# A change to a kernel

A Trainium2 kernel in Tile for eight cores. Each change is traced through the code before it is run; then its result is given, and at the end why.

## The inputs

From the reference program:

~~~python
kernel_name = 'mk_conv_preact_d2_conv_nhwc256_r2_291665'
_drawn_inputs = setup_float32
def setup_float32(seed: int=0):
    np.random.seed(seed)
    _w = jnp.asarray
    def _rec_inputs():
        import jax
        import jax.numpy as jnp
        _gk = jax.random.key(0)
        x = 7.22e-05 + 1 * jax.random.normal(jax.random.fold_in(_gk, 1), (32, 32, 32, 128), jnp.float32)
        return x
    x = _rec_inputs()
    def _L0_conv_setup():
        import jax, jax.numpy as jnp
        import numpy as np
        B, V, H, CIN, S = (32, 32, 32, 128, 128)
        key = jax.random.key(0)
        k1, k2 = jax.random.split(key)
        x = jax.random.normal(k1, (B, V, H, CIN), dtype=jnp.float32)
        accumulators = jax.random.uniform(k2, (V, H, CIN, S), dtype=jnp.float32, minval=0.1, maxval=1.1)
        return {'x': x, 'accumulators': accumulators}
    _L0_conv_all = _L0_conv_setup()
    _L0_conv_in = {k: v for k, v in _L0_conv_all.items() if k in ('accumulators',)}
    del _L0_conv_all
    def _L1_conv_setup():
        import jax, jax.numpy as jnp
        import numpy as np
        NEG_SLOPE = 0.01
        LN_EPS = 1e-05
        L2_EPS = 1e-12
        key = jax.random.key(0)
        ks = jax.random.split(key, 8)
        B, T, N, C = (16, 32, 32, 128)
        local_feat = jax.random.normal(ks[0], (B, T, N, C), dtype=jnp.float32)
        global_feat = jax.random.normal(ks[1], (B, C), dtype=jnp.float32)
        pos = jax.random.normal(ks[2], (B, T * N, 3), dtype=jnp.float32)
        adj_w = jax.random.normal(ks[3], (C, C), dtype=jnp.float32) * (1.0 / np.sqrt(C))
        affine_w = jax.random.normal(ks[4], (C, C), dtype=jnp.float32) * np.sqrt(2.0 / C)
        affine_b = jnp.zeros((C,), dtype=jnp.float32)
        ln_g = jnp.ones((C,), dtype=jnp.float32)
        ln_b = jnp.zeros((C,), dtype=jnp.float32)
        return {'local_feat': local_feat, 'global_feat': global_feat, 'pos': pos, 'adj_w': adj_w, 'affine_w': affine_w, 'affine_b': affine_b, 'ln_g': ln_g, 'ln_b': ln_b}
    _L1_conv_all = _L1_conv_setup()
    _L1_conv_in = {k: v for k, v in _L1_conv_all.items() if k in ('global_feat', 'pos', 'adj_w', 'affine_w', 'affine_b', 'ln_g', 'ln_b')}
    del _L1_conv_all
    return {'x': x, 'L0_conv_accumulators': _L0_conv_in['accumulators'], 'L1_conv_global_feat': _L1_conv_in['global_feat'], 'L1_conv_pos': _L1_conv_in['pos'], 'L1_conv_adj_w': _L1_conv_in['adj_w'], 'L1_conv_affine_w': _L1_conv_in['affine_w'], 'L1_conv_affine_b': _L1_conv_in['affine_b'], 'L1_conv_ln_g': _L1_conv_in['ln_g'], 'L1_conv_ln_b': _L1_conv_in['ln_b']}
def setup_float32(seed=0):
    import zlib
    import numpy as np
    out = dict(_drawn_inputs(seed))
    spreads = {'L1_conv_affine_b': (0.0, 0.1), 'L1_conv_ln_g': (1.0, 0.2), 'L1_conv_ln_b': (0.0, 0.1)}
    factors = {}
    for name, (base, spread) in spreads.items():
        noise = np.random.default_rng([zlib.crc32(name.encode()), seed]).standard_normal(out[name].shape)
        drawn = base * np.exp(spread * noise) if base else spread * noise
        out[name] = jnp.asarray(drawn.astype(out[name].dtype))
    for name, factor in factors.items():
        out[name] = (out[name] * factor).astype(out[name].dtype)
    return out
def setup_inputs():
    return {k: jnp.asarray(v).astype(jnp.bfloat16) for k, v in setup_float32(0).items()}
~~~

## The kernel

This version passes the check below. Parts that the changes do not touch are left out, as marked.

~~~python
import numpy as np
from concourse import mybir
import concourse.bass as bass
from concourse.libnrt import PhysicalAddress
from concourse.replica_groups import get_dma_mask_from_physical, logical_to_physical_core_id
BF = mybir.dt.bfloat16
F = mybir.dt.float32
ALU = mybir.AluOpType
ACT = mybir.ActivationFunctionType
AX = mybir.AxisListType
ENG = mybir.EngineType
G8 = [list(range(8))]
RB = 14.667662567
CB = 2.0 ** -8
LN2 = 0.6931471805599453
def input_shard_spec():
    a = ("core_a", "core_b", "hbm")
    return {
        "x": (None, a, None, None),
        "L0_conv_accumulators": (a, None, None, None),
    }
def kernel(tc, ins, outs):
# ... lines 23 to 25 left out
    out_d = outs[0][:, :, :, :].rearrange("b h w c -> (b h w) c")
    pid = nc.sync.partition_id()
    nc.scalar.preload_act_table_set("natural_log_exp_and_others")
    from contextlib import ExitStack
    es = ExitStack()
    with es:
        const = es.enter_context(tc.sbuf_pool(name="const", bufs=1))
        main = es.enter_context(tc.sbuf_pool(name="main", bufs=1))
        work = es.enter_context(tc.sbuf_pool(name="work", bufs=2))
        gpool = es.enter_context(tc.sbuf_pool(name="gpool", bufs=3))
        epool = es.enter_context(tc.sbuf_pool(name="epool", bufs=4))
        xt = main.tile([128, 32, 128], BF, name="xt")
        xv = x_d.rearrange("b v h c -> (b v) h c")
        for k in range(4):
            nc.sync.dma_start(out=xt[:, 8 * k:8 * k + 8, :], in_=xv[:, 8 * k:8 * k + 8, :])
        accv = acc_d.rearrange("v (q two) (k j) s -> (two k) v q (j s)", two=2, j=2)
        acc = [main.tile([128, 4, 4, 256], BF, name="acc%d" % i) for i in range(4)]
        W = const.tile([128, 128], BF, name="W")
        Aw = const.tile([128, 128], BF, name="Aw")
        vecs = const.tile([128, 3, 128], BF, name="vecs")
        bcol = const.tile([128, 1], BF, name="bcol")
        nc.sync.dma_start(out=bcol[:], in_=ins["L1_conv_affine_b"][:].rearrange("(d o) -> d o", o=1))
        nc.sync.dma_start(out=W[:], in_=ins["L1_conv_adj_w"][:, :])
        nc.sync.dma_start(out=Aw[:], in_=ins["L1_conv_affine_w"][:, :])
        for i, n in enumerate(("L1_conv_ln_g", "L1_conv_ln_b")):
            nc.sync.dma_start(out=vecs[:, i + 1, :], in_=ins[n][:].partition_broadcast(128))
        def load_acc(i, v):
            return nc.sync.dma_start(out=acc[i][:, v], in_=accv[:, v, 4 * i:4 * i + 4])
        for v in range(4):
            load_acc(0, v)
        def block_ones(t, cols, step_p, step_c, width, val):
            nc.gpsimd.memset(t, val)
            nc.gpsimd.affine_select(out=t, in_=t, compare_op=ALU.is_ge, fill=0.0, base=0,
                                    pattern=[[-step_c, cols]], channel_multiplier=step_p)
            nc.gpsimd.affine_select(out=t, in_=t, compare_op=ALU.is_ge, fill=0.0, base=width - 1,
                                    pattern=[[step_c, cols]], channel_multiplier=-step_p)
        bsel = const.tile([128, 32], BF, name="bsel")
        block_ones(bsel[:], 32, 1, 4, 4, 2.0 ** -12)
        ident = const.tile([128, 128], BF, name="ident")
# ... lines 65 to 67 left out
        bselT = const.tile([32, 128], F, name="bselT")
# ... lines 69 to 73 left out
        cen = const.tile([128, 128], BF, name="cen")
# ... lines 75 to 77 left out
        gavg = const.tile([128, 32, 4], F, name="gavg")
# ... lines 79 to 83 left out
        onesf = const.tile([128, 1], F, name="onesf")
        nc.gpsimd.memset(onesf[:], 1.0)
        ones = const.tile([128, 1], BF, name="ones")
        nc.gpsimd.memset(ones[:], 1.0)
        epsb = const.tile([128, 1], F, name="epsb")
        nc.gpsimd.memset(epsb[:], 1e-5)
        rnb = const.tile([128, 1], F, name="rnb")
        rnbx = const.tile([128, 1], F, name="rnbx")
        nc.gpsimd.memset(rnbx[:], RB)
        sb_ = const.tile([128, 1], F, name="sb_")
        nc.gpsimd.memset(sb_[:], -12 * LN2)
        esel = const.tile([128, 32, 64], BF, name="esel")
        nid = const.tile([128, 32], BF, name="nid")
        nc.gpsimd.tensor_scalar(nid[:], ident[:, 0:32], -1.0, None, op0=ALU.mult)
        nc.gpsimd.tensor_copy(esel[:], nid[:].rearrange("p (h o) -> p h o", o=1).broadcast_to([128, 32, 64]))
        e_t = [main.tile([128, 4, 4, 33], BF, name="e%d" % i) for i in range(3)]
        for t in e_t:
            nc.gpsimd.memset(t[:, :, :, 32:33], 1.0)
        rhs2 = const.tile([128, 256], BF, name="rhs2")
        bcB = const.tile([128, 4, 128], BF, name="bcB")
        hs = [main.tile([128, 8, 128], BF, name="hs%d" % i) for i in range(2)]
        cb = const.tile([128, 1], F, name="cb")
        nc.gpsimd.memset(cb[:], CB)
        zt = const.tile([128, 128], BF, name="zt")
        nc.vector.memset(zt[:], 0.0)
        def warm(pool, n, **kw):
            d = pool.tile([128, 512], F, name="warm", **kw)
            for _ in range(n):
                nc.tensor.matmul(d[:], lhsT=zt[:, 0:128], rhs=zt.rearrange("p (o f) -> p o f", o=1).broadcast_to([128, 4, 128]), start=True, stop=True, skip_group_check=True)
        mxs = [const.tile([128, 128], BF, name="mx%d" % i) for i in range(2)]
        mTs = [const.tile([128, 128], BF, name="mT%d" % i) for i in range(2)]
        for t in mxs:
            nc.gpsimd.memset(t[:], 0.0)
        MR = [slice(0, 8), slice(8, 32)]
        x2 = main.tile([128, 32, 128], BF, name="x2")
        xs = x2
        def xs_scale(ch, a=0, b=8):
            sl = slice(8 * ch + a, 8 * ch + b)
            nc.vector.tensor_tensor(xs[:, sl, :], xt[:, sl, :], ssx[:, 0:1, :].broadcast_to([128, b - a, 128]), op=ALU.mult)
        def xs_shift(ch, a=0, b=8):
            sl = slice(8 * ch + a, 8 * ch + b)
            nc.vector.tensor_tensor(xs[:, sl, :], xs[:, sl, :], ssx[:, 1:2, :].broadcast_to([128, b - a, 128]), op=ALU.add)
        ps0 = ExitStack()
        ps = ps0.enter_context(tc.psum_pool(name="psL0", bufs=2))
        flag = const.tile([1, 1], mybir.dt.int32, name="flag")
        wr = const.tile([128, 1], F, name="wr")
        def bound():
            sb = [const.tile([128, 128], BF, name="wm%d" % i) for i in range(2)]
            prev = W
            for i in range(3):
                wp = ps.tile([128, 128], F, name="wp%d" % i, tag="pt")
                nc.tensor.matmul(wp[:], lhsT=prev[:], rhs=prev[:], start=True, stop=True)
                if i < 2:
                    nc.vector.tensor_scalar(sb[i][:], wp[:], 1e4, -1e4, op0=ALU.min, op1=ALU.max)
                    prev = sb[i]
            ws = const.tile([128, 128], F, name="ws")
            nc.scalar.activation(ws[:], wp[:], ACT.Square, accum_out=wr[:])
        def bound_flag():
            wt = ps.tile([128, 1], F, name="wt", tag="pt")
            nc.tensor.matmul(wt[:], lhsT=onesf[:].broadcast_to([128, 128]), rhs=wr[:], start=True, stop=True)
            nc.vector.tensor_scalar(flag[:], wt[0:1, :], 2.4 ** 16, None, op0=ALU.is_le)
            nc.vector.tensor_scalar(rnb[:], wt[:], 2.4 ** 16, RB + 40.0, op0=ALU.is_le, op1=ALU.mult)
            nc.vector.tensor_scalar(rnb[:], rnb[:], -40.0, None, op0=ALU.add)
        def weights():
            wc = ps.tile([128, 2, 512], F, name="wc", tag="pt")
            nc.tensor.matmul(wc[:, 0, 0:128], lhsT=Aw[:], rhs=cen[:], start=True, stop=True)
            nc.tensor.matmul(wc[:, 1, 0:128], lhsT=bcol[:].broadcast_to([128, 128]), rhs=cen[:], start=True, stop=True)
            nc.scalar.copy(rhs2[:, 0:128], wc[:, 0, 0:128])
            nc.scalar.activation(bcB[:, 0, :], wc[:, 1, 0:128], ACT.Identity, bias=cb[:])
            for i in range(1, 4):
                nc.gpsimd.tensor_copy(bcB[:, i, :], bcB[:, 0, :])
            nc.gpsimd.tensor_copy(rhs2[:, 128:256], W[:])
        with tc.manual_schedule(engines={ENG.PE, ENG.DVE}):
            warm(ps, 6, tag="yp")
            s1 = ps.tile([32, 2, 128], F, name="s1", tag="R")
            s2 = ps.tile([32, 2, 128], F, name="s2", tag="R")
            xm = main.tile([128, 32, 32], BF, name="xm")
            xm1 = acc[3].rearrange("p a b c -> p (a b c)")[:, 0:2048].rearrange("p (h g i) -> p h g i", h=32, g=32)
            for k in range(4):
                xk = xt[:, 8 * k:8 * k + 8, :]
                x2k = x2[:, 8 * k:8 * k + 8, :]
                nc.vector.tensor_tensor(x2k, xk, xk, op=ALU.mult)
                for h in range(8):
                    f = dict(start=(k == 0 and h == 0), stop=(k == 3 and h == 7), skip_group_check=True)
                    nc.tensor.matmul(s1[:, 0], lhsT=bsel[:], rhs=xt[:, 8 * k + h], **f)
                for h in range(8):
                    f = dict(start=(k == 0 and h == 0), stop=(k == 3 and h == 7), skip_group_check=True)
                    nc.tensor.matmul(s2[:, 0], lhsT=bsel[:], rhs=x2[:, 8 * k + h], **f)
            for k in range(2):
                xk = xt[:, 16 * k:16 * k + 16, :].rearrange("p h (g i) -> p (h g) i", i=4)
                xmk = xm1[:, 16 * k:16 * k + 16].rearrange("p h g i -> p (h g) i")
                nc.vector.tensor_tensor(xmk, xk[:, :, 0:2], xk[:, :, 2:4], op=ALU.max)
            st = const.tile([32, 64], F, name="st")
# ... lines 177 to 181 left out
            sg = const.tile([32, 8, 64], F, name="sg")
# ... lines 183 to 185 left out
            def xm_(k):
                xmk = xm1[:, 16 * k:16 * k + 16].rearrange("p h g i -> p (h g) i")
                nc.vector.tensor_tensor(xm[:, 16 * k:16 * k + 16].rearrange("p h g -> p (h g)"), xmk[:, :, 0], xmk[:, :, 1], op=ALU.max)
            mv = const.tile([32, 64], F, name="mv")
            red = nc.vector.tensor_reduce(mv[:], sg.rearrange("b r f -> b f r"), axis=AX.X, op=ALU.add)
            ss = const.tile([32, 64], F, name="ss")
            tmp = const.tile([32, 32], F, name="tmp")
# ... lines 193 to 199 left out
            sse = ps.tile([128, 64], F, name="sse", tag="yp")
            nc.tensor.matmul(sse[:], lhsT=bselT[:], rhs=ss[:], start=True, stop=True)
            xm_(1)
            for k in range(4, 16):
                d = load_acc(k // 4, k % 4)
                tc.add_manual_dep(d.ins, red.ins.name, mybir.DependencyInfo(mybir.DependencyClass.Sync, mybir.DependencyReason.DATA))
            warm(ps, 4, tag="pt")
            ssc = const.tile([128, 2, 32], BF, name="ssc")
            nc.vector.tensor_copy(ssc[:], sse.rearrange("p (t g) -> p t g", t=2))
            ssx = const.tile([128, 2, 128], BF, name="ssx")
            nc.vector.tensor_copy(ssx.rearrange("p t (g i) -> p (t g) i", i=4),
                                  ssc.rearrange("p t (g i) -> p (t g) i", i=1).broadcast_to([128, 64, 4]))
            def m_part(i):
                x_ = xm[:, MR[i], :]
                n = MR[i].stop - MR[i].start
                nc.vector.tensor_tensor(x_, x_, ssc[:, 0:1, :].broadcast_to([128, n, 32]), op=ALU.mult)
                nc.vector.tensor_tensor(x_, x_, ssc[:, 1:2, :].broadcast_to([128, n, 32]), op=ALU.add)
                nc.vector.tensor_reduce(mxs[i][:, MR[i]], x_, axis=AX.X, op=ALU.max)
                mtp = ps.tile([128, 128], BF, name="mtp%d" % i, tag="R")
                nc.tensor.transpose(mtp[:], mxs[i][:], ident[:])
                return mtp
# ... lines 221 to 225 left out
        Y = main.tile([128, 4, 8, 128], BF, name="Y")
        x1 = [main.tile([128, 8, 128], BF, name="x1_%d" % i) for i in range(4)]
        bst = main.tile([128, 4, 4, 6], F, name="bst")
        def bn(b, ch):
            nc.vector.bn_stats(bst[:, b, ch, :], Y[:, ch].rearrange("p r (b f) -> p r b f", b=4)[:, :, b, :])
        with tc.collective(replica_groups=G8, shared_outs=[Y[:]], sems=4) as cc, ps0:
            def l0_exp(u):
                ch, u2 = divmod(u, 2)
                et = e_t[u % 3]
                yp = ps.tile([128, 2, 2, 128], F, name="yp")
# ... lines 236 to 244 left out
            def l0_out(u):
                ch, u2 = divmod(u, 2)
                et = e_t[u % 3]
                pt = ps.tile([128, 2, 512], F, name="pt")
                for q in range(2):
                    for v in range(4):
                        sl0 = (4 * q + v) * 33
                        for j in range(2):
                            for ab in range(2):
                                nc.tensor.matmul(pt[:, ab, sl0:sl0 + 33],
                                                 lhsT=acc[ch][64 * ab:64 * ab + 64, v, 2 * u2 + q, 128 * j:128 * j + 128],
                                                 rhs=et[64 * ab:64 * ab + 64, 2 * q + j, v, :],
                                                 start=(j == 0), stop=(j == 1), skip_group_check=True)
                R = ps.tile([128, 4, 128], F, name="R")
                for hh in range(4):
                    h = 4 * u + hh
                    nc.tensor.matmul(R[:, hh], lhsT=xt[:, h, :], rhs=ident[:], start=(hh == 0), stop=False, skip_group_check=True)
                    nc.tensor.matmul(R[:, hh], lhsT=ident[:, h:h + 1].broadcast_to([128, 128]), rhs=mTs[min(ch, 1)][:], start=False, stop=True, skip_group_check=True)
                L = work.tile([128, 4, 4, 33], F, name="L")
                nc.scalar.activation(L.rearrange("p (q a) v b -> p a q (v b)", a=2), pt[:, :, 0:264].rearrange("p a (q f) -> p a q f", q=2), ACT.Ln)
                T = work.tile([128, 4, 4, 32], F, name="T")
                (nc.vector if u >= 6 else nc.gpsimd).tensor_tensor(T.rearrange("p h v b -> p (h v) b"), L.rearrange("p h v b -> p (h v) b")[:, :, 0:32],
                                        L.rearrange("p h v b -> p (h v) b")[:, :, 32:33].broadcast_to([128, 16, 32]), op=ALU.subtract)
                xo = x1[ch].rearrange("p s (b v j) -> p j v (s b)", b=4, v=4)[:, 4 * u2:4 * u2 + 4]
                nc.vector.tensor_tensor(xo, T[:], R.rearrange("p h (b v) -> p h v b", v=4), op=ALU.add)
                if u2 == 1:
                    inc = cc.remote_dma_broadcast_einops(Y[:, ch], x1[ch][:], remote_sem=cc.sems[ch], rearrange="R P S F -> S P R F")
                    incs.append(inc)
            incs = []
            def arrived(ch):
                cc.wait_inc(cc.sems[ch], incs[ch], acquire=[Y[:, ch]])
# ... lines 276 to 303 left out
                warm(ps, 15, tag="yp")
                arrived(2)
                bn(0, 2)
                bn(1, 2)
                for b in (2, 3):
                    bn(b, 1)
                bn(2, 2)
                arrived(3)
                bn(0, 3)
        gat = [[(main.tile([128, 8, w], BF, name="gat%d_%d" % (i, c)), c) for c in range(0, 512, w)] for i, w in enumerate([512] * 6 + [256] * 2)]
        gats = [t[:] for l in gat for t, _ in l]
        obs = [main.tile([128, 4, 128], BF, name="ob%d" % i) for i in range(8)]
        gm = const.tile([128, 4, 4], F, name="gm")
        m2 = const.tile([128, 4, 2], F, name="m2")
        bag = const.tile([128, 4, 2], F, name="bag")
        nmr = const.tile([128, 4], F, name="nmr")
        with tc.collective(replica_groups=G8, shared_outs=gats, sems=12) as cc, \
                tc.psum_pool(name="psS", bufs=3, reuse_waits="tile") as psS, \
                tc.psum_pool(name="psU", bufs=2, reuse_waits="tile") as psU, \
                tc.psum_pool(name="psM", bufs=3, reuse_waits="tile") as psM:
            def gn_a(b0, b1):
                n = b1 - b0
                for b in range(b0, b1):
                    nc.vector.bn_aggr(bag[:, b], bst[:, b])
                a = slice(b0, b1)
                if n == 1:
                    nc.vector.scalar_tensor_tensor(bag[:, b0, 1:2], bag[:, b0, 0:1], bag[:, b0, 0:1], bag[:, b0, 1:2], op0=ALU.mult, op1=ALU.add)
                else:
                    nc.vector.tensor_tensor(m2[:, a, 0], bag[:, a, 0], bag[:, a, 0], op=ALU.mult)
                    nc.vector.tensor_tensor(bag[:, a, 1], m2[:, a, 0], bag[:, a, 1], op=ALU.add)
            def gn_b(b0, b1):
                n = b1 - b0
                a = slice(b0, b1)
                gp = psM.tile([128, n, 2], F, name="gp", tag="misc")
                nc.tensor.matmul(gp.rearrange("p b t -> p (b t)"), lhsT=gavg.rearrange("p a b -> p (a b)"),
                                 rhs=bag[:, a, :].rearrange("p b t -> p (b t)"), start=True, stop=True)
                return gp
            def gn_d(b0, b1, gp):
                n = b1 - b0
                a = slice(b0, b1)
                nc.vector.tensor_copy(gm[:, a, 0:2], gp[:])
                if n == 1:
                    nc.vector.scalar_tensor_tensor(gm[:, a, 2], gm[:, a, 0], gm[:, b0, 0:1], gm[:, a, 1], op0=ALU.mult, op1=ALU.subtract)
                else:
                    nc.vector.tensor_tensor(gm[:, a, 2], gm[:, a, 0], gm[:, a, 0], op=ALU.mult)
                    nc.vector.tensor_tensor(gm[:, a, 2], gm[:, a, 2], gm[:, a, 1], op=ALU.subtract)
                nc.vector.tensor_scalar(gm[:, a, 2], gm[:, a, 2], 0.0, -1.0, op0=ALU.min, op1=ALU.mult)
                nc.scalar.activation(gm[:, a, 3], gm[:, a, 2], ACT.Ln, bias=epsb[:])
                nc.scalar.activation(gm[:, a, 3], gm[:, a, 3], ACT.Exp, scale=-0.5)
            def gn_c(b0, b1):
                a = slice(b0, b1)
                nc.vector.scalar_tensor_tensor(nmr[:, a], gm[:, a, 0], -1.0, gm[:, a, 3], op0=ALU.mult, op1=ALU.mult)
            st_ = [dict() for _ in range(4)]
            def pro_g(b):
                g = gpool.tile([128, 4, 8, 32], BF, name="g")
                nc.vector.tensor_scalar(g[:], Y.rearrange("p a r (b f) -> p a r b f", b=4)[:, :, :, b, :],
                                        gm[:, b, 3:4], nmr[:, b:b + 1], op0=ALU.mult, op1=ALU.add)
                gf = g.rearrange("p a r f -> p (a r f)")
                g2 = work.tile([128, 1024], BF, name="g2")
                if b == 0:
                    nc.vector.tensor_tensor(g2[:, 0:640], gf[:, 0:640], gf[:, 0:640], op=ALU.mult)
                    nc.scalar.activation(g2[:, 640:1024], gf[:, 640:1024], ACT.Square)
                else:
                    nc.vector.tensor_tensor(g2[:, 0:512], gf[:, 0:512], gf[:, 0:512], op=ALU.mult)
                    nc.gpsimd.tensor_tensor(g2[:, 512:1024], gf[:, 512:1024], gf[:, 512:1024], op=ALU.mult)
                q = work.tile([128, 8, 128], BF, name="q")
                qn = work.tile([128, 8, 128], BF, name="qn")
                st_[b].update(gf=gf, g2=g2, q=q, qn=qn, qf=qn.rearrange("d i f -> d (i f)").rearrange("d (ch rv j) -> d j rv ch", ch=4, j=8))
            def pro_x(b):
                xc = main.tile([128, 1024], BF, name="xc%d" % b)
                for ch in range(4):
                    nc.gpsimd.tensor_copy(xc.rearrange("p (r v ch j) -> p ch r v j", ch=4, v=4, j=8)[:, ch],
                                          Y[:, ch].rearrange("p r (b v j) -> p r b v j", b=4, v=4)[:, :, b])
                st_[b].update(xc=xc)
            def pro_nq(b):
                nq = psM.tile([128, 8], F, name="nq", tag="misc")
                g2 = st_[b]["g2"]
                for i in range(8):
                    nc.tensor.matmul(nq[:, i:i + 1], lhsT=g2[:, 128 * i:128 * i + 128], rhs=ones[:], start=True, stop=True, skip_group_check=True)
                st_[b].update(nq=nq)
            def pro_rn(b):
                rn = work.tile([128, 8], F, name="rn")
                rnh = const.tile([128, 8], BF, name="rnh") if b == 0 else None
                nc.vector.tensor_scalar(rn[:], st_[b]["nq"][:], 1e-24, None, op0=ALU.max)
                nc.scalar.activation(rn[:], rn[:], ACT.Ln, scale=2.0 ** 40)
                if b == 0:
                    nc.scalar.activation(rnh[:], rn[:], ACT.Exp, scale=-0.5, bias=rnb[:])
                nc.scalar.activation(rn[:], rn[:], ACT.Exp, scale=-0.5, bias=rnb[:])
                st_[b].update(rn=rn, rnh=rnh)
            def pro_n(b):
                pro_nq(b)
                pro_rn(b)
            def h_mm(b, a, t):
                gf = st_[b]["gf"]
                for k in range(4):
                    i = 4 * a + k
                    nc.tensor.matmul(t[:, k], lhsT=gf[:, 128 * i:128 * i + 128], rhs=rhs2[:, 0:128], start=True, stop=True, skip_group_check=True)
            def h_evac(b, a, t):
                nc.vector.tensor_tensor(hs[b % 2][:, 4 * a:4 * a + 4, 0:128], t, bcB[:], op=ALU.add)
            def pro_h(b, a):
                t = psM.tile([128, 4, 128], F, name="hp", tag="misc")
                h_mm(b, a, t)
                h_evac(b, a, t[:])
            def pro_qm(b, a):
                t = psM.tile([128, 4, 128], F, name="qp", tag="misc")
                gf = st_[b]["gf"]
                for k in range(4):
                    i = 4 * a + k
                    nc.tensor.matmul(t[:, k], lhsT=gf[:, 128 * i:128 * i + 128], rhs=W[:], start=True, stop=True, skip_group_check=True)
                nc.vector.tensor_tensor(st_[b]["q"][:, 4 * a:4 * a + 4, :], t[:],
                                        st_[b]["rn"][:, 4 * a:4 * a + 4].rearrange("p (i o) -> p i o", o=1).broadcast_to([128, 4, 128]), op=ALU.mult)
            def pro_q(b):
                qT = psM.tile([128, 8, 128], BF, name="qT", tag="misc")
                for i in range(8):
                    nc.tensor.transpose(qT[:, i], st_[b]["q"][:, i], ident[:])
                nc.vector.tensor_copy(st_[b]["qn"][:], qT[:])
            def pro_first():
                b = 0
                s0 = st_[0]
                ht = [psU.tile([128, 4, 128], F, name="ht%d" % a, tag="u") for a in range(2)]
                q0 = [psS.tile([128, 512], F, name="q%d" % a, tag="S") for a in range(2)]
                def q_mm(a):
                    nc.tensor.matmul(q0[a][:], lhsT=W[:], rhs=s0["gf"][:, 512 * a:512 * a + 512], start=True, stop=True)
                    nc.scalar.copy(s0["q"].rearrange("p i f -> p (i f)")[:, 512 * a:512 * a + 512], q0[a][:])
                h_mm(b, 0, ht[0])
# ... lines 429 to 441 left out
                rB = psM.tile([128, 8, 128], BF, name="rB", tag="misc")
# ... lines 443 to 446 left out
                for a in range(2):
                    h = slice(4 * a, 4 * a + 4)
                    nc.vector.tensor_tensor(s0["qn"][:, h], s0["q"][:, h], rB[:, h], op=ALU.mult)
                gn_c(1, 4)
            us, Es = {}, {}
            def core_s(k):
                un, i = divmod(k, 8)
                b, hf = divmod(un, 2)
                S = psS.tile([128, 512], F, name="S")
                nc.tensor.matmul(S[:], lhsT=st_[b]["gf"][:, 128 * i:128 * i + 128], rhs=st_[b]["qf"][:, 4 * hf:4 * hf + 4], start=True, stop=True)
                E = epool.tile([128, 512], BF, name="E")
                nc.scalar.activation(E[:], S[:], ACT.Exp, scale=st_[b]["rn"][:, i:i + 1])
                Es[k] = E
            def core_av(k):
                un, i = divmod(k, 8)
                if i == 0:
                    us[un] = psU.tile([128, 4, 128], F, name="u")
                u, E = us[un], Es.pop(k)
                for jj in range(4):
                    nc.tensor.matmul(u[:, jj], lhsT=E[:, 128 * jj:128 * jj + 128], rhs=hs[(un // 2) % 2][:, i, :],
                                     start=(i == 0 and jj == 0), stop=(i == 7), skip_group_check=True)
            ts_ = {}
            def post_a(un):
                u = us.pop(un)
                sm = work.tile([128, 2, 4], F, name="sm")
                ust = work.tile([128, 4, 6], F, name="ust")
                uag = work.tile([128, 4, 2], F, name="uag")
                for jj in range(4):
                    nc.vector.bn_stats(ust[:, jj], u[:, jj])
                for jj in range(4):
                    nc.vector.bn_aggr(uag[:, jj], ust[:, jj])
                nc.vector.scalar_tensor_tensor(sm[:, 0], uag[:, :, 0], 1e-5 / CB ** 2, uag[:, :, 0], op0=ALU.mult, op1=ALU.mult)
                nc.vector.tensor_tensor(sm[:, 0], uag[:, :, 1], sm[:, 0], op=ALU.add)
                nc.scalar.activation(sm[:, 1], sm[:, 0], ACT.Ln, scale=2.0 ** -24)
                nc.scalar.activation(sm[:, 1], sm[:, 1], ACT.Exp, scale=-0.5, bias=sb_[:])
                ts_[un] = (u, uag, sm)
            def post_t(un):
                u, uag, sm = ts_[un]
                t = work.tile([128, 4, 128], BF, name="t")
                nc.vector.tensor_tensor(sm[:, 0], uag[:, :, 0], sm[:, 1], op=ALU.mult)
                nc.vector.tensor_tensor(t[:], u[:], sm[:, 1].rearrange("p (c o) -> p c o", o=1).broadcast_to([128, 4, 128]), op=ALU.mult)
                nc.gpsimd.tensor_tensor(t[:], t[:], sm[:, 0].rearrange("p (c o) -> p c o", o=1).broadcast_to([128, 4, 128]), op=ALU.subtract)
                ts_[un] = t
            def post_p(un):
                t = ts_[un]
                e = nc.gpsimd if un < 4 else nc.vector
                e.tensor_tensor(t[:], t[:], vecs[:, 1:2, :].broadcast_to([128, 4, 128]), op=ALU.mult)
                e.tensor_tensor(t[:], t[:], vecs[:, 2:3, :].broadcast_to([128, 4, 128]), op=ALU.add)
            def post_b(un):
                b, hf = divmod(un, 2)
                t = ts_.pop(un)
                t2 = work.tile([128, 4, 128], BF, name="t2")
                nc.vector.scalar_tensor_tensor(t2[:], t[:], 0.01, t[:], op0=ALU.mult, op1=ALU.max)
                ym = psM.tile([128, 4, 128], BF, name="ym", tag="misc")
                for jj in range(4):
                    nc.tensor.transpose(ym[:, jj], st_[b]["xc"].rearrange("p (t j) -> p j t", j=8)[:, 4 * hf + jj], ident[:])
                nc.vector.tensor_tensor(obs[un][:], t2[:], ym[:], op=ALU.add)
            def send(un, cols=(0, 512), sems=None, groups=((1, 2, 3, 4, 5, 6, 7),), last=False):
                b, hf = divmod(un, 2)
                c0, c1 = cols
                sems = sems or [un]
                obf = obs[un].rearrange("p j c -> p (j c)")[:, c0:c1]
                gt = next(t for t, c in gat[un] if c == c0)
                for arm in tc.SwitchCoreId([ENG.Pool], n=128):
                    r = arm.logical % 8
                    root = arm.logical - r
                    d = logical_to_physical_core_id(root, 0)
                    if r == 0:
                        if un == 0:
                            cc.wait_entry_barrier(synchronizes=gats)
                        for sem, grp in zip(sems, groups):
                            n_inc = sum(bin(get_dma_mask_from_physical(logical_to_physical_core_id(root + k, 0), d)).count("1") for k in grp)
                            cc.wait_inc(cc.sems[sem], n_inc, acquire=[gt[:, grp[0]:grp[-1] + 1]])
                    else:
                        dst = PhysicalAddress.from_phys(d)
                        sem = next(s_ for s_, grp in zip(sems, groups) if r in grp)
                        cc.remote_dma(gt[:, r], obf, remote_sem=cc.sems[sem], pid=dst.pnc, routing_id=dst.rid,
                                      dma_engine_mask=get_dma_mask_from_physical(arm.pa.phys, d), local_sem=cc.sems[11])
                        if last:
                            n_loc = 10 * bin(get_dma_mask_from_physical(arm.pa.phys, d)).count("1")
                            cc.wait_inc(cc.sems[11], n_loc, acquire_for_writing=[t_[:] for t_ in obs], block_collective=True)
                ov = out_d.rearrange("(r b p f) c -> p r b (f c)", r=8, b=4, f=8)[:, :, b, 512 * hf + c0:512 * hf + c1]
                nc.sync.dma_start(out=ov[:, 0], in_=obf, cond=(pid == 0))
                for grp in groups:
                    g0, g1 = grp[0], grp[-1] + 1
                    nc.sync.dma_start(out=ov[:, g0:g1], in_=gt[:, g0:g1], cond=(pid == 0))
            def tail_ym(un):
                b, hf = divmod(un, 2)
                ym = psM.tile([128, 4, 128], BF, name="ym", tag="misc")
                for jj in range(4):
                    nc.tensor.transpose(ym[:, jj], st_[b]["xc"].rearrange("p (t j) -> p j t", j=8)[:, 4 * hf + jj], ident[:])
                yms[un] = ym
            def tail_stats(un):
                u = us.pop(un)
                sm = work.tile([128, 2, 4], F, name="sm")
                ust = work.tile([128, 4, 6], F, name="ust")
                uag = work.tile([128, 4, 2], F, name="uag")
                ts_[un] = (u, uag, sm)
                return ([lambda jj=jj: nc.vector.bn_stats(ust[:, jj], u[:, jj]) for jj in range(4)],
                        [lambda jj=jj: nc.vector.bn_aggr(uag[:, jj], ust[:, jj]) for jj in range(4)],
                        [lambda: nc.vector.scalar_tensor_tensor(sm[:, 0], uag[:, :, 0], 1e-5 / CB ** 2, uag[:, :, 0], op0=ALU.mult, op1=ALU.mult),
                         lambda: nc.vector.tensor_tensor(sm[:, 0], uag[:, :, 1], sm[:, 0], op=ALU.add),
                         lambda: nc.scalar.activation(sm[:, 1], sm[:, 0], ACT.Ln, scale=2.0 ** -24),
                         lambda: nc.scalar.activation(sm[:, 1], sm[:, 1], ACT.Exp, scale=-0.5, bias=sb_[:])])
            def run(*fs):
                for f in fs:
                    f()
            def tail_t(un, act):
                u, uag, sm = ts_.pop(un)
                t = [work.tile([128, 2, 128], BF, name="ta%d" % i) for i in range(2)]
                if act:
                    nc.vector.scalar_tensor_tensor(sm[:, 0], uag[:, :, 0], -1.0, sm[:, 1], op0=ALU.mult, op1=ALU.mult)
                for jj in range(4):
                    o = t[jj // 2][:, jj % 2]
                    if act:
                        nc.scalar.activation(o, u[:, jj], ACT.Identity, scale=sm[:, 1, jj:jj + 1], bias=sm[:, 0, jj:jj + 1])
                    else:
                        nc.vector.tensor_scalar(o, u[:, jj], uag[:, jj, 0:1], sm[:, 1, jj:jj + 1], op0=ALU.subtract, op1=ALU.mult)
                ts_[un] = t
            def tail_ops(un, engs):
                ts = ts_.pop(un)
                ym = yms.pop(un)
                res = []
                for i, e in enumerate(engs):
                    t, t2, h = ts[i], work.tile([128, 2, 128], BF, name="tb%d" % i), slice(2 * i, 2 * i + 2)
                    def aff(v, op, e=e, t=t):
                        e.tensor_tensor(t[:], t[:], vecs[:, v:v + 1, :].broadcast_to([128, 2, 128]), op=op)
                    def leak(t=t, t2=t2):
                        nc.vector.scalar_tensor_tensor(t2[:], t[:], 0.01, t[:], op0=ALU.mult, op1=ALU.max)
                    def add(t2=t2, h=h):
                        nc.vector.tensor_tensor(obs[un][:, h], t2[:], ym[:, h], op=ALU.add)
                    res += [lambda aff=aff: aff(1, ALU.mult), lambda aff=aff: aff(2, ALU.add), leak, add]
                return res
            yms = {}
            def tail5():
                bn_, ag, sm_ = tail_stats(5)
                run(*bn_, *ag, *sm_)
            def tail6():
                g0, b0, l0, a0, g1, b1, l1, a1 = tail_ops(5, [nc.vector, nc.vector])
                bn_, ag, sm_ = tail_stats(6)
                run(g0, g1, b0, b1, *bn_, *ag, *sm_, l0, l1, a0, a1)
                send(5)
            def tail7():
                g0, b0, l0, a0, g1, b1, l1, a1 = tail_ops(6, [nc.vector, nc.gpsimd])
                bn_, ag, sm_ = tail_stats(7)
                run(*bn_, g1, b1, g0, *ag, b0, sm_[0], l0, sm_[1], sm_[2], sm_[3], a0)
                send(6, (0, 256), [6])
                run(l1, a1)
                send(6, (256, 512), [10])
                tail_t(7, True)
                g0, b0, l0, a0, g1, b1, l1, a1 = tail_ops(7, [nc.vector, nc.vector])
                run(g0, b0, l0, g1, a0)
                send(7, (0, 256), [7])
                run(b1, l1, a1)
                send(7, (256, 512), [8, 9], ((1, 2, 3, 4), (5, 6, 7)), last=True)
            inj = []
            def at(k, f, *a):
                inj.append((k, f, a))
            for un in range(5):
                o = 8 * (un + 1)
                at(o, post_a, un)
                at(o + 2.6, post_t, un)
                at(o + (3.8 if un < 4 else 7.4), post_p, un)
                d = {3: 9, 4: 7.5}.get(un, 11.6)
                at(o + d, post_b, un)
                at(o + d + 0.1, send, un)
            at(48, tail5)
            at(50.6, tail_t, 5, False)
            at(53, tail_ym, 5)
            at(56, tail6)
            at(63.5, tail_t, 6, True)
            at(60, tail_ym, 6)
            at(61, tail_ym, 7)
            at(64, tail7)
            for b in range(1, 4):
                o = 16 * (b - 1)
                if b > 1:
                    at(o - 9.6, pro_g, b)
                    at(o + 3, pro_x, b)
                at(o + 0.5, pro_n, b)
                d = 2 if b == 1 else 1
                at(o + d, pro_h, b, 0)
                at(o + d + 1, pro_h, b, 1)
                at(o + 5, pro_qm, b, 0)
                at(o + 6, pro_qm, b, 1)
                at(o + 8.5, pro_q, b)
            inj.sort(key=lambda e: e[0])
            with tc.manual_schedule(engines={ENG.PE, ENG.DVE, ENG.Pool}):
# ... lines 635 to 641 left out
                gn_c(0, 1)
                pro_g(0)
                pro_first()
                core_s(0)
                core_s(1)
                core_s(2)
                pro_g(1)
                pro_x(0)
                pro_x(1)
# ... lines 651 to 657 left out
                for _, f, a in inj:
                    f(*a)
        safe = nc.values_load(flag[0:1, 0:1], min_val=0, max_val=1, skip_runtime_bounds_check_because="0 or 1 from a compare")
        with tc.If(safe < 1):
            scr = [t.rearrange("p a b c -> p (a b c)") for t in acc]
            yb, g, g2, ntok = (scr[0][:, 1024 * i:1024 * i + 1024] for i in range(4))
            nfT, qn, xcp, Et = (scr[1][:, 1024 * i:1024 * i + 1024] for i in range(4))
            En, ob = (scr[2][:, 1024 * i:1024 * i + 1024] for i in range(2))
            t1, t2 = (scr[2][:, 2048 + 128 * i:2048 + 128 * i + 128] for i in range(2))
            mine = scr[3]
            gs = const.tile([128, 2], F, name="gs")
            rn = const.tile([128, 8], F, name="rnx")
            sm = const.tile([128, 12], F, name="smx")
            hst = hs[0]
            with tc.psum_pool(name="psX", bufs=1) as ps:
                with tc.For_i(0, 4) as bi:
                    nc.vector.tensor_copy(yb.rearrange("p (a r f) -> p a r f", a=4, r=8), Y[:, :, :, bass.ds(bi * 32, 32)])
                    nc.vector.tensor_copy(gs[:, 0:1], gm.rearrange("p b f -> p (b f)")[:, bass.ds(bi * 4 + 3, 1)])
                    nc.vector.tensor_copy(gs[:, 1:2], nmr[:, bass.ds(bi, 1)])
                    nc.vector.tensor_scalar(g, yb, gs[:, 0:1], gs[:, 1:2], op0=ALU.mult, op1=ALU.add)
                    nc.vector.tensor_tensor(g2, g, g, op=ALU.mult)
                    pa = ps.tile([128, 512], F, name="pa")
                    for i in range(8):
                        nc.tensor.matmul(pa[:, i:i + 1], lhsT=g2[:, 128 * i:128 * i + 128], rhs=ones[:], start=True, stop=True, skip_group_check=True)
                    nc.vector.tensor_scalar(rn[:], pa[:, 0:8], 1e-24, None, op0=ALU.max)
                    nc.scalar.activation(rn[:], rn[:], ACT.Ln, scale=2.0 ** 40)
                    nc.scalar.activation(rn[:], rn[:], ACT.Exp, scale=-0.5, bias=rnbx[:])
                    pt = ps.tile([128, 8, 128], BF, name="ptx")
                    for i in range(8):
                        nc.tensor.transpose(pt[:, i], g[:, 128 * i:128 * i + 128], ident[:])
                    nc.vector.tensor_tensor(ntok.rearrange("p (i f) -> p i f", i=8), pt[:],
                                            rn.rearrange("p (i o) -> p i o", o=1).broadcast_to([128, 8, 128]), op=ALU.mult)
                    for i in range(8):
                        nc.tensor.transpose(pt[:, i], ntok[:, 128 * i:128 * i + 128], ident[:])
# ... lines 692 to 702 left out
                    S = ps.tile([128, 1024], F, name="Sx")
                    u = ps.tile([128, 128], F, name="ux")
                    xT = ps.tile([128, 128], BF, name="xTx")
# ... lines 706 to 752 left out
~~~

## The check

Each version is built for the chip and then run in the instruction-level simulator with its race detector on. The run must end, and the outputs must be finite and agree with the reference within bounds. A version can fail by a data race, a semaphore race, a deadlock, NaN or inf, wrong values, a read of memory that it has not written, or a refusal by the build. The simulator fills memory that was never written with NaN and refuses most reads of bytes that still belong to an earlier tile. Tile gives a tile its slot at its first write; tiles of one tag take their slots in the order in which the code first writes them, while other ready work may be reordered; a deadlock over slots is found when the kernel is built. The race detector takes semaphore waits and drains, with what follows from them, as order. Queue order serves between TensorE's matmuls and transposes, except in the row-tile case below; on another engine it does not order a compute instruction's write after an earlier compute instruction's read, whatever the distance. It also counts as data races, when nothing orders them, two engines on one PSUM bank and 32-partition quadrant, reads included; two matmuls from different row tiles of one tiling mode into one bank and quadrant; and two Pool instructions in which different Q7 cores both read or both write the same 16 partitions, the cores being counted from each operand's start partition. A wait on an engine's compute instruction covers its earlier compute instructions. Most reads of SBUF or PSUM bytes last written under another tensor's name are refused, padding included.

## Change 1, to the kernel above

~~~diff
--- before.py
+++ after.py
@@ -32,7 +32,7 @@
         const = es.enter_context(tc.sbuf_pool(name="const", bufs=1))
         main = es.enter_context(tc.sbuf_pool(name="main", bufs=1))
         work = es.enter_context(tc.sbuf_pool(name="work", bufs=2))
-        gpool = es.enter_context(tc.sbuf_pool(name="gpool", bufs=3))
+        gpool = es.enter_context(tc.sbuf_pool(name="gpool", bufs=4))
         epool = es.enter_context(tc.sbuf_pool(name="epool", bufs=4))
         xt = main.tile([128, 32, 128], BF, name="xt")
         xv = x_d.rearrange("b v h c -> (b v) h c")
@@ -101,7 +101,7 @@
             nc.gpsimd.memset(t[:, :, :, 32:33], 1.0)
         rhs2 = const.tile([128, 256], BF, name="rhs2")
         bcB = const.tile([128, 4, 128], BF, name="bcB")
-        hs = [main.tile([128, 8, 128], BF, name="hs%d" % i) for i in range(2)]
+        hs = [main.tile([128, 8, 128], BF, name="hs%d" % i) for i in range(4)]
         cb = const.tile([128, 1], F, name="cb")
         nc.gpsimd.memset(cb[:], CB)
         zt = const.tile([128, 128], BF, name="zt")
@@ -366,8 +366,8 @@
                 else:
                     nc.vector.tensor_tensor(g2[:, 0:512], gf[:, 0:512], gf[:, 0:512], op=ALU.mult)
                     nc.gpsimd.tensor_tensor(g2[:, 512:1024], gf[:, 512:1024], gf[:, 512:1024], op=ALU.mult)
-                q = work.tile([128, 8, 128], BF, name="q")
-                qn = work.tile([128, 8, 128], BF, name="qn")
+                q = main.tile([128, 8, 128], BF, name="q%d" % b)
+                qn = main.tile([128, 8, 128], BF, name="qn%d" % b)
                 st_[b].update(gf=gf, g2=g2, q=q, qn=qn, qf=qn.rearrange("d i f -> d (i f)").rearrange("d (ch rv j) -> d j rv ch", ch=4, j=8))
             def pro_x(b):
                 xc = main.tile([128, 1024], BF, name="xc%d" % b)
@@ -382,7 +382,7 @@
                     nc.tensor.matmul(nq[:, i:i + 1], lhsT=g2[:, 128 * i:128 * i + 128], rhs=ones[:], start=True, stop=True, skip_group_check=True)
                 st_[b].update(nq=nq)
             def pro_rn(b):
-                rn = work.tile([128, 8], F, name="rn")
+                rn = const.tile([128, 8], F, name="rn%d" % b)
                 rnh = const.tile([128, 8], BF, name="rnh") if b == 0 else None
                 nc.vector.tensor_scalar(rn[:], st_[b]["nq"][:], 1e-24, None, op0=ALU.max)
                 nc.scalar.activation(rn[:], rn[:], ACT.Ln, scale=2.0 ** 40)
@@ -399,7 +399,7 @@
                     i = 4 * a + k
                     nc.tensor.matmul(t[:, k], lhsT=gf[:, 128 * i:128 * i + 128], rhs=rhs2[:, 0:128], start=True, stop=True, skip_group_check=True)
             def h_evac(b, a, t):
-                nc.vector.tensor_tensor(hs[b % 2][:, 4 * a:4 * a + 4, 0:128], t, bcB[:], op=ALU.add)
+                nc.vector.tensor_tensor(hs[b][:, 4 * a:4 * a + 4, 0:128], t, bcB[:], op=ALU.add)
             def pro_h(b, a):
                 t = psM.tile([128, 4, 128], F, name="hp", tag="misc")
                 h_mm(b, a, t)
@@ -463,7 +463,7 @@
                     us[un] = psU.tile([128, 4, 128], F, name="u")
                 u, E = us[un], Es.pop(k)
                 for jj in range(4):
-                    nc.tensor.matmul(u[:, jj], lhsT=E[:, 128 * jj:128 * jj + 128], rhs=hs[(un // 2) % 2][:, i, :],
+                    nc.tensor.matmul(u[:, jj], lhsT=E[:, 128 * jj:128 * jj + 128], rhs=hs[un // 2][:, i, :],
                                      start=(i == 0 and jj == 0), stop=(i == 7), skip_group_check=True)
             ts_ = {}
             def post_a(un):
@@ -489,7 +489,7 @@
                 ts_[un] = t
             def post_p(un):
                 t = ts_[un]
-                e = nc.gpsimd if un < 4 else nc.vector
+                e = nc.gpsimd
                 e.tensor_tensor(t[:], t[:], vecs[:, 1:2, :].broadcast_to([128, 4, 128]), op=ALU.mult)
                 e.tensor_tensor(t[:], t[:], vecs[:, 2:3, :].broadcast_to([128, 4, 128]), op=ALU.add)
             def post_b(un):
@@ -578,50 +578,45 @@
                     res += [lambda aff=aff: aff(1, ALU.mult), lambda aff=aff: aff(2, ALU.add), leak, add]
                 return res
             yms = {}
-            def tail5():
-                bn_, ag, sm_ = tail_stats(5)
+            def tail6a():
+                g0, b0, l0, a0, g1, b1, l1, a1 = tail_ops(6, [nc.gpsimd, nc.vector])
+                run(g0, b0, g1, b1, l1, a1)
+                send(6, (256, 512), [10])
+                late.extend([l0, a0])
+            def tail6b():
+                run(*late)
+                send(6, (0, 256), [6])
+            def tail7():
+                bn_, ag, sm_ = tail_stats(7)
                 run(*bn_, *ag, *sm_)
-            def tail6():
-                g0, b0, l0, a0, g1, b1, l1, a1 = tail_ops(5, [nc.vector, nc.vector])
-                bn_, ag, sm_ = tail_stats(6)
-                run(g0, g1, b0, b1, *bn_, *ag, *sm_, l0, l1, a0, a1)
-                send(5)
-            def tail7():
-                g0, b0, l0, a0, g1, b1, l1, a1 = tail_ops(6, [nc.vector, nc.gpsimd])
-                bn_, ag, sm_ = tail_stats(7)
-                run(*bn_, g1, b1, g0, *ag, b0, sm_[0], l0, sm_[1], sm_[2], sm_[3], a0)
-                send(6, (0, 256), [6])
-                run(l1, a1)
-                send(6, (256, 512), [10])
                 tail_t(7, True)
                 g0, b0, l0, a0, g1, b1, l1, a1 = tail_ops(7, [nc.vector, nc.vector])
                 run(g0, b0, l0, g1, a0)
                 send(7, (0, 256), [7])
                 run(b1, l1, a1)
                 send(7, (256, 512), [8, 9], ((1, 2, 3, 4), (5, 6, 7)), last=True)
+            late = []
             inj = []
             def at(k, f, *a):
                 inj.append((k, f, a))
-            for un in range(5):
+            for un in range(6):
                 o = 8 * (un + 1)
                 at(o, post_a, un)
                 at(o + 2.6, post_t, un)
-                at(o + (3.8 if un < 4 else 7.4), post_p, un)
-                d = {3: 9, 4: 7.5}.get(un, 11.6)
+                at(o + 3.8, post_p, un)
+                d = 9.5 if un < 4 else 8.5
                 at(o + d, post_b, un)
                 at(o + d + 0.1, send, un)
-            at(48, tail5)
-            at(50.6, tail_t, 5, False)
-            at(53, tail_ym, 5)
-            at(56, tail6)
-            at(63.5, tail_t, 6, True)
-            at(60, tail_ym, 6)
+            at(56, post_a, 6)
+            at(58.6, tail_t, 6, False)
+            at(59, tail_ym, 6)
+            at(59.6, tail6a)
             at(61, tail_ym, 7)
+            at(62.5, tail6b)
             at(64, tail7)
-            for b in range(1, 4):
-                o = 16 * (b - 1)
+            for b, o in ((1, 0), (2, 7), (3, 14)):
                 if b > 1:
-                    at(o - 9.6, pro_g, b)
+                    at(o - 3, pro_g, b)
                     at(o + 3, pro_x, b)
                 at(o + 0.5, pro_n, b)
                 d = 2 if b == 1 else 1
~~~

### Trace

1. The diff, hunk by hunk.
   - `gpool` goes from 3 to 4 slots of tag `g`.
   - `hs` goes from 2 to 4 tiles.
   - `q` and `qn` move from `work` (2 slots each) to `main`, one tile per b.
   - `rn` moves from `work` to `const`, one per b.
   - `h_evac` and `core_av` index `hs` by b instead of b % 2.
   - `post_p` runs on Pool for every unit.
   - `tail5` and the old `tail6` go. Unit 5 takes the post path, and unit 6 is split into `tail6a` and `tail6b` (semaphores 10 and 6, tiles `gat6_256` and `gat6_0`).
   - The schedule moves: units 0 to 5 use `post_*`, and the prologues of b = 2 and 3 start at o = 7 and 14.

2. hs indexing. `h_evac` writes `hs[b]`, and `core_av` reads `hs[un // 2]`. Unit 0 reads hs[0], unit 3 reads hs[1], unit 7 reads hs[3]. Writer and reader agree for all b. The printed fallback has `hst = hs[0]`, which still exists. Part of `pro_first` is left out; `h_mm(b, 0, ht[0])` with b = 0 shows it working on hs[0].

3. Prologue order. For b = 2: `pro_g` at 4, `pro_n` at 7.5, `pro_h` at 8 and 9, `pro_x` at 10, `pro_qm` at 12 and 13, `pro_q` at 15.5. For b = 3: 11, 14.5, 15 and 16, 17, 19 and 20, 22.5. `core_s` needs b = 2 from k = 32 and b = 3 from k = 48, so each `gf`, `qf` and `rn` is set well before use. `pro_g` reads `gm` and `nmr` for b = 2 and 3; `gn_c(1, 4)` stands at the end of `pro_first`, ahead of the injected calls. Every `rn` passes through the max before the Ln, so the move adds no unwritten read.

4. Could g2, with two slots, run short? g2 of b = 2 is written at 4 and takes the slot of b = 0, last read in the first prologue. g2 of b = 3 is written at 11 and takes that of b = 1, read by `pro_nq(1)` at 0.5. With four g slots none is reused at all, and each b keeps its `gf`. No slot cycle there.

5. PSUM. psS 3, psU 2 and psM 3 make eight banks, unchanged. Each `hp`, `qp`, `nq` and `qT` is evacuated in its own call. The late `ym` tiles are unit 5 at 56.5 (consumed in the call), unit 6 at 59 and unit 7 at 61. At most two are held beside three slots, and no `misc` allocation comes after them. Accumulator u: unit 7 first writes at k = 56 into the slot of unit 5, whose last read is `post_t(5)` at 50.6. Unit 6 is read by `tail_t(6, False)` at 58.6 on DVE. No cycle appears.

6. Unit 5 and Pool. `post_p` reads t and `vecs`, both SBUF, so Pool may run it; the Trainium skill's page on PSUM bars Pool only from PSUM. t of unit 5 is written at 50.6 and consumed at 56.5; t of unit 4 lives from 42.6 to 48.5. Two slots suffice. In `post_t` the Pool subtraction and the two Pool operations keep identical partitions per core.

7. Unit 6 tail. `post_a(6)` sets `ts_[6]`, `tail_t(6, False)` turns it into two `ta` tiles at 58.6, and `tail_ym` sets `yms[6]` at 59. `tail6a` at 59.6 pops both. Its closures l0 and a0 hold t2 and `ym`, and run in `tail6b` at 62.5. `late` is bound before any injected call runs. Half 1 is written into `obs[6][:, 2:4]` before columns 256 to 512 are sent; half 0 goes before columns 0 to 256. `tail_t(7, True)` at 64 takes the second `ta` slots. The removed `tail5` and `tail6` carried `send(5)`, which the loop now supplies.

8. Semaphores. Sends are units 0 to 5 once each, 6 twice and 7 twice: ten, matching `n_loc = 10 * ...`. Receivers wait on sems 0 to 5, 10, 6, 7, 8 and 9, each used for one send only. Core 0 waits for 10 before 6, and the senders issue in that order. Senders wait for nothing from core 0 after the entry barrier, so its Pool waits end. The last send still holds the `obs` wait.

9. Space. The growth is g +2,048, hs +4,096, q and qn +16,384 − 8,192, rn +64: 14,400 bytes per partition. The total of the printed tiles before the change:
   - `main`: xt 8,192; acc 32,768; e 3,168; hs 4,096; x2 8,192; xm 2,048; Y 8,192; x1 8,192; bst 384; gat 6 × 8,192 + 4 × 4,096 = 65,536; obs 8,192; xc 8,192. Sum 157,152.
   - `work`, per slot: L 2,112; T 2,048; g2 2,048; q and qn 4,096; rn, sm, ust, uag 192; t and t2 2,048; ta and tb 2,048. Sum 14,592, doubled 29,184.
   - `gpool` 6,144 and `epool` 4,096.
   - `const`: esel 4,096; sg 2,048; bcB 1,024; vecs 768; six of 512 (bselT, gavg, rhs2, ws, ssx and the mx pair) 3,072; mT and wm pairs 1,024; W, Aw, ident, cen, zt 1,280; st, mv, ss 768; tmp and ssc 256; bsel and nid 128; small ones about 600. Sum about 15,060.

   Together about 211,600.

10. Limit. The Trainium skill's SBUF page gives trn2 224 KiB active, less 16 KiB for DMA descriptors: about 208 KiB, or 212,992 bytes. The old total fits with about 1,350 bytes to spare. The left-out lines can only add, so that margin is an upper bound. The new total is about 226,000, some 13,000 over.

11. Can a lifetime rule give the room back? `main` and `const` have one slot per name, and each name here is distinct (`q0` to `q3`, `qn0` to `qn3`, `hs0` to `hs3`). All SBUF pools are opened on one ExitStack and stay open through the fallback. The code itself lays `xm1` and the fallback scratch by hand over `acc`, and `xs` over `x2`, which fits a nearly full memory. If only the 224 KiB bound held, 229,376 bytes, the version would fit with about 3,300 to spare. The page's "≈" leaves that doubt, but the descriptor carve-out is stated for this chip.

12. Weighing. Order, slots, PSUM and semaphores close. The riskiest new order is unit 6's split send, closed by the ten sends and by half 1 being written before its send. The space total exceeds the stated usable SBUF by far more than the uncertainty in the small tiles, and is met at build time, before any run. The forecast is a refusal by the build for lack of SBUF.

Verdict before the run: the build refuses it (chance of passing: 32 in 100).

### Result

The version was refused by the build.

~~~text
ValueError: Not enough space for pool "work" with 20.4375 kb per partition, max_allocated=0 in MemoryType.SB. There was 19.5 kb per partition left
Pool allocated at kernel.py:40
~~~

## Trying a fix

Steps 9 and 10 found it. `work` needs 20,928 bytes, 19,968 remain; `gpool` (8,192) and `epool` (4,096) likely follow, a 13,248-byte deficit. The new `q` and `qn` tiles take 16,384; laid over `acc[0]` and `acc[1]`, idle after `l0_out`, they keep every early prologue.

~~~diff
--- before.py
+++ after.py
@@ -367,6 +367,5 @@
                     nc.vector.tensor_tensor(g2[:, 0:512], gf[:, 0:512], gf[:, 0:512], op=ALU.mult)
                     nc.gpsimd.tensor_tensor(g2[:, 512:1024], gf[:, 512:1024], gf[:, 512:1024], op=ALU.mult)
-                q = main.tile([128, 8, 128], BF, name="q%d" % b)
-                qn = main.tile([128, 8, 128], BF, name="qn%d" % b)
+                q, qn = (acc[i].rearrange("p a b c -> p (a b c)")[:, 1024 * b:1024 * b + 1024].rearrange("p (i f) -> p i f", i=8) for i in range(2))
                 st_[b].update(gf=gf, g2=g2, q=q, qn=qn, qf=qn.rearrange("d i f -> d (i f)").rearrange("d (ch rv j) -> d j rv ch", ch=4, j=8))
             def pro_x(b):
~~~

Removing 16,384 bytes from `main` leaves 36,352 for the 33,216 of the three remaining pools, 3,136 spare. Each b has its own 1,024 columns, and the views keep the tensor name of `acc`, as `xm1` does. Tile orders their writes after the matmul reads of `l0_out`, and the fallback's writes after the last `qf` reads. The risks are a left-out line that needs a tile instead of a view, and an order fault hidden by the refusal; steps 3 to 8 make the latter unlikely. Chance of passing: 82 in 100.

The patched version passed the check.

The run confirms that the patched version builds and passes the check; it was not run on a chip. The patch cures the shortage and keeps the whole change, schedule included. What it gives up is separate storage: the views share bytes with `acc`, which `l0_out` reads and the fallback rewrites, so those accesses are ordered. That `gpool` and `epool` follow remains an inference.

## Why change 1 failed

Every open SBUF pool takes its full size on each partition, and together they must fit in what the Trainium skill's SBUF page leaves on trn2, about 208 KiB. The build applies this while it places the pools, and the message is that test failing. Before the change, two `work` slots each served `q` and `qn` for all four b, and `gpool` and `hs` were smaller, so the total stayed inside the limit.

On a chip. The build refuses this version, so no program exists and nothing reaches a chip.

The trace in hindsight. The forecast was right for the right cause; steps 9 and 10 decided it. Their growth of 14,400 and `work` sum of 14,592 per slot before the change recount exactly.

Step 8 is false in "so its Pool waits end": core 0's `cc.wait_inc` calls have no `block_collective=True`, so they execute no Pool wait and gate later accesses to the `acquire=` buffers. Its count of ten sends holds.

The result speaks against step 11's 224 KiB bound: under the 208 KiB limit, the 19.5 kb left puts the bytes taken close to the printed `main` plus `const`, though left-out lines keep this an inference. That step names the hand-laid views over `acc` only as a sign of a nearly full memory; the patched version gets its room in that same way. The `const` total rested partly on "small ones about 600" and on left-out lines, which could only add. No second fault showed.

To carry over. When a change moves tiles from a slotted pool into per-name pools, or adds slots or tiles, in a nearly full SBUF, add up every pool in bytes against about 208 KiB on trn2, and count all pools, since the build may name an early one.
